# A change to a kernel

A Trainium2 kernel in Tile for eight cores. Each change is traced through the code before it is run; then its result is given, and at the end why.

## The reference

~~~python
import numpy as np
import jax
import jax.numpy as jnp
def _softmax(x, axis=-1):
    return jax.nn.softmax(x, axis=axis)
def _gelu(x):
    return jax.nn.gelu(x, approximate=True)
def _silu(x):
    return jax.nn.silu(x)
def _sigmoid(x):
    return jax.nn.sigmoid(x)
def _layernorm(x, axis=-1, eps=1e-05):
    m = jnp.mean(x, axis=axis, keepdims=True)
    v = jnp.var(x, axis=axis, keepdims=True)
    return (x - m) / jnp.sqrt(v + eps)
def _scatter_add(tgt, idx, src, axis=0):
    return tgt.at[idx].add(src)
def _segment_sum(src, seg, n):
    return jax.ops.segment_sum(src, seg, n)
kernel_name = 'mk_prb_d1_jaxref_r8_989fe9'
def setup_float32(seed: int=0):
    np.random.seed(seed)
    _w = jnp.asarray
    def _L0_attn_setup():
        import jax, jax.numpy as jnp
        import numpy as np
        H = 16
        TOPK_RATIO = 0.05
        LN_EPS = 1e-05
        def _layernorm(t, gamma, beta):
            mu = t.mean(-1, keepdims=True)
            var = t.var(-1, keepdims=True)
            return (t - mu) * jax.lax.rsqrt(var + LN_EPS) * gamma + beta
        key = jax.random.key(0)
        ks = jax.random.split(key, 4)
        B, N, C = (2, 256, 128)
        x = jax.random.normal(ks[0], (B, N, C), dtype=jnp.float32)
        Wqkv = jax.random.normal(ks[1], (3 * C, C), dtype=jnp.float32) * (1.0 / np.sqrt(C))
        Wproj = jax.random.normal(ks[2], (C, C), dtype=jnp.float32) * (1.0 / np.sqrt(C))
        return {'x': x, 'Wqkv': Wqkv, 'bqkv': jnp.zeros((3 * C,), jnp.float32), 'q_gamma': jnp.ones((C // H,), jnp.float32), 'q_beta': jnp.zeros((C // H,), jnp.float32), 'k_gamma': jnp.ones((C // H,), jnp.float32), 'k_beta': jnp.zeros((C // H,), jnp.float32), 'alpha': jnp.full((H,), 0.5, jnp.float32), 'Wproj': Wproj, 'bproj': jnp.zeros((C,), jnp.float32)}
    _L0_attn_in = _L0_attn_setup()
    def _L0_ffn_setup():
        import jax, jax.numpy as jnp
        import numpy as np
        NUM_OPS, B, T, D = (8, 8, 64, 128)
        key = jax.random.key(0)
        k1, k2, k3, k4 = jax.random.split(key, 4)
        x = jax.random.normal(k1, (B, T, D), dtype=jnp.float32)
        W = jax.random.normal(k2, (NUM_OPS, D, D), dtype=jnp.float32) * 0.02
        b = jnp.zeros((NUM_OPS, D), dtype=jnp.float32)
        logits = 0.001 * jax.random.normal(k3, (NUM_OPS,), dtype=jnp.float32)
        u = jax.random.uniform(k4, (NUM_OPS,), dtype=jnp.float32, minval=1e-06, maxval=1.0 - 1e-06)
        return {'x': x, 'W': W, 'b': b, 'logits': logits, 'u': u}
    _L0_ffn_in = _L0_ffn_setup()
    _d = {'L0_attn_x': _L0_attn_in['x'], 'L0_attn_Wqkv': _L0_attn_in['Wqkv'], 'L0_attn_bqkv': _L0_attn_in['bqkv'], 'L0_attn_q_gamma': _L0_attn_in['q_gamma'], 'L0_attn_q_beta': _L0_attn_in['q_beta'], 'L0_attn_k_gamma': _L0_attn_in['k_gamma'], 'L0_attn_k_beta': _L0_attn_in['k_beta'], 'L0_attn_alpha': _L0_attn_in['alpha'], 'L0_attn_Wproj': _L0_attn_in['Wproj'], 'L0_attn_bproj': _L0_attn_in['bproj'], 'L0_ffn_W': _L0_ffn_in['W'], 'L0_ffn_b': _L0_ffn_in['b'], 'L0_ffn_logits': _L0_ffn_in['logits'], 'L0_ffn_u': _L0_ffn_in['u']}
    _x0 = _d['L0_attn_x']
    _d['L0_attn_x'] = jax.random.normal(jax.random.fold_in(jax.random.key(0), 1), (32, 256, 128), dtype=_x0.dtype)
    del _x0
    return _d
def reference_float32(L0_attn_x, L0_attn_Wqkv, L0_attn_bqkv, L0_attn_q_gamma, L0_attn_q_beta, L0_attn_k_gamma, L0_attn_k_beta, L0_attn_alpha, L0_attn_Wproj, L0_attn_bproj, L0_ffn_W, L0_ffn_b, L0_ffn_logits, L0_ffn_u):
    def _L0_attn_ref(x, Wqkv, bqkv, q_gamma, q_beta, k_gamma, k_beta, alpha, Wproj, bproj):
        import jax, jax.numpy as jnp
        import numpy as np
        H = 16
        TOPK_RATIO = 0.05
        LN_EPS = 1e-05
        def _layernorm(t, gamma, beta):
            mu = t.mean(-1, keepdims=True)
            var = t.var(-1, keepdims=True)
            return (t - mu) * jax.lax.rsqrt(var + LN_EPS) * gamma + beta
        B, N, C = x.shape
        D = C // H
        qkv = (x @ Wqkv.T + bqkv).reshape(B, N, 3, H, D).transpose(2, 0, 3, 1, 4)
        q, k, v = (qkv[0], qkv[1], qkv[2])
        q = _layernorm(q, q_gamma, q_beta)
        k = _layernorm(k, k_gamma, k_beta)
        scores = jnp.einsum('bhnd,bhmd->bhnm', q, k) / jnp.sqrt(jnp.float32(D))
        aw = jax.nn.softmax(scores, axis=-1)
        topk = max(1, int(N * TOPK_RATIO))
        kth = jax.lax.top_k(aw, topk)[0][..., -1:]
        mask = (aw >= kth).astype(aw.dtype)
        aws = aw * mask
        aws = aws / (aws.sum(-1, keepdims=True) + 1e-08)
        o_s = jnp.einsum('bhnm,bhmd->bhnd', aws, v)
        qf = jax.nn.softmax(q, axis=-1)
        kf = jax.nn.softmax(k, axis=-1)
        kv = jnp.einsum('bhnd,bhne->bhde', kf, v)
        z = jnp.einsum('bhnd,bhd->bhn', qf, kf.sum(axis=2))
        o_l = jnp.einsum('bhnd,bhde->bhne', qf, kv) / (z[..., None] + 1e-06)
        a = jax.nn.sigmoid(alpha).reshape(1, H, 1, 1)
        o = (a * o_s + (1.0 - a) * o_l).transpose(0, 2, 1, 3).reshape(B, N, C)
        return o @ Wproj.T + bproj
    def _L0_ffn_ref(x, W, b, logits, u):
        import jax, jax.numpy as jnp
        import numpy as np
        NUM_OPS, B, T, D = (8, 8, 64, 128)
        gumbel = -jnp.log(-jnp.log(u))
        idx = jnp.argmax(jax.nn.log_softmax(logits) + gumbel)
        out = jnp.einsum('btd,de->bte', x, W[idx]) + b[idx]
        return out
    x = L0_attn_x
    xn = _layernorm(x, axis=-1)
    x = x + _L0_attn_ref(xn, L0_attn_Wqkv, L0_attn_bqkv, L0_attn_q_gamma, L0_attn_q_beta, L0_attn_k_gamma, L0_attn_k_beta, L0_attn_alpha, L0_attn_Wproj, L0_attn_bproj) + _L0_ffn_ref(xn, L0_ffn_W, L0_ffn_b, L0_ffn_logits, L0_ffn_u)
    return x
_drawn_inputs = setup_float32
def setup_float32(seed=0):
    import zlib
    import numpy as np
    out = dict(_drawn_inputs(seed))
    spreads = {'L0_attn_bqkv': (0.0, 0.1),
     'L0_attn_q_gamma': (1.0, 0.2),
     'L0_attn_q_beta': (0.0, 0.1),
     'L0_attn_k_gamma': (1.0, 0.2),
     'L0_attn_k_beta': (0.0, 0.8),
     'L0_attn_alpha': (0.5, 0.6),
     'L0_attn_bproj': (0.0, 0.1),
     'L0_ffn_b': (0.0, 0.1)}
    factors = {}
    for name, (base, spread) in spreads.items():
        noise = np.random.default_rng([zlib.crc32(name.encode()), seed]).standard_normal(out[name].shape)
        drawn = base * np.exp(spread * noise) if base else spread * noise
        out[name] = jnp.asarray(drawn.astype(out[name].dtype))
    for name, factor in factors.items():
        out[name] = (out[name] * factor).astype(out[name].dtype)
    return out
def setup_inputs():
    return {k: jnp.asarray(v).astype(jnp.bfloat16) for k, v in setup_float32(0).items()}
def reference(**inputs):
    out = reference_float32(**{k: v.astype(jnp.float32) for k, v in inputs.items()})
    return jax.tree.map(lambda v: v.astype(jnp.bfloat16), out)
~~~

## The kernel

This version passes the check below.

~~~python
import numpy as np
import ml_dtypes
import concourse.bass as bass
from concourse import mybir
F32, F16, BF16, F32R, U16 = mybir.dt.float32, mybir.dt.float16, mybir.dt.bfloat16, mybir.dt.float32r, mybir.dt.uint16
ALU = mybir.AluOpType
AF = mybir.ActivationFunctionType
AX = mybir.AxisListType
NB = 4
SCALE = 1.0 / float(np.sqrt(8.0))
EPS = 1e-5
def input_shard_spec():
    return {"L0_attn_x": (("core_a", "core_b", "hbm"), None, None)}
def kernel(tc, ins, outs):
    nc = tc.nc
    V, A, G, T, S = nc.vector, nc.scalar, nc.gpsimd, nc.tensor, nc.sync
    x, out = ins["L0_attn_x"], outs[0]
    blk = (np.arange(128)[:, None] // 8 == np.arange(128)[None, :] // 8).astype(np.float32)
    eye = np.eye(128, dtype=np.float32)
    sel = np.zeros((128, 4, 128), np.float32)
    for g in range(4):
        for j in range(4):
            for d in range(8):
                sel[32 * g + 8 * j + d, j, 32 * g + d] = 1.0
    selq = sel.copy()
    for g in range(4):
        selq[:, :, 32 * g + 16:32 * g + 24] = sel[:, :, 32 * g:32 * g + 8]
    coefs = np.repeat(np.array([-0.5, -0.5, -0.5, -0.5, 2.0 ** -14, 16.0], np.float16)[:, None], 1024, 1)
    c16 = nc.inline_tensor(np.concatenate([eye, eye - blk / 8, blk], 1).astype(np.float16), name="c16")
    cs16 = nc.inline_tensor(np.stack([sel, selq], 1).reshape(128, 1024).astype(np.float16), name="cs16")
    nexp = np.kron(np.eye(32, dtype=np.float32), -np.ones((1, 8), np.float32))
    cn16 = nc.inline_tensor(np.kron(np.eye(2, dtype=np.float32), nexp).astype(np.float16), name="cn16")
    ck16 = nc.inline_tensor(coefs, name="ck16")
    with (
        tc.sbuf_pool(name="const", bufs=1) as cp,
        tc.sbuf_pool(name="batch", bufs=2) as bp,
        tc.sbuf_pool(name="work", bufs=4) as wp,
        tc.psum_pool(name="ps", bufs=1) as pp,
        tc.tile_pool(name="dram", bufs=1, space=bass.MemoryType.DRAM) as dp,
    ):
        xts = [cp.tile([128, 2, 128], BF16, name=f"xt{b}") for b in range(NB)]
        S.dma_start(out=xts[0][:], in_=x[0].rearrange("(p t) c -> p t c", t=2))
        wq = cp.tile([128, 3, 128], BF16, name="wq")
        A.dma_start(out=wq[:], in_=ins["L0_attn_Wqkv"].rearrange("(s o) c -> o s c", s=3))
        k16 = cp.tile([128, 3, 128], F16, name="k16")
        S.dma_start(out=k16[:], in_=c16[:, :].rearrange("p (a b) -> p a b", a=3))
        ident, cmat, bmask = k16[:, 0, :], k16[:, 1, :], k16[:, 2, :]
        A.preload_act_table_set("natural_log_exp_and_others")
        rw = cp.tile([1, 640], BF16, name="rw")
        off, o = {}, 0
        for nm in ("L0_attn_bqkv", "L0_attn_q_gamma", "L0_attn_k_gamma", "L0_attn_q_beta", "L0_attn_k_beta",
                   "L0_attn_alpha", "L0_ffn_logits", "L0_ffn_u"):
            n = ins[nm].shape[0]
            off[nm] = (o, n)
            o += n
        def row(nm, lo=0, n=None):
            a, m = off[nm]
            return rw[0:1, a + lo:a + lo + (m if n is None else n)]
        def load_row(eng, nm):
            eng.dma_start(out=row(nm), in_=ins[nm][:].unsqueeze(0))
        load_row(S, "L0_attn_bqkv")
        bavg = cp.tile([128, 128], F32R, name="bavg")
        for nm in ("L0_attn_k_gamma", "L0_attn_k_beta", "L0_attn_q_gamma", "L0_attn_q_beta"):
            load_row(S, nm)
        ksel = cp.tile([128, 2, 4, 128], F16, name="ksel")
        S.dma_start(out=ksel[:], in_=cs16[:, :].rearrange("p (a j c) -> p a j c", a=2, j=4))
        for b in range(1, NB):
            S.dma_start(out=xts[b][:], in_=x[b].rearrange("(p t) c -> p t c", t=2))
        wp_ = cp.tile([128, 128], BF16, name="wp_")
        S.dma_start(out=wp_[:], in_=ins["L0_attn_Wproj"][:, :])
        kexp = cp.tile([64, 512], F16, name="kexp")
        S.dma_start(out=kexp[:], in_=cn16[:, :])
        load_row(S, "L0_attn_alpha")
        for nm in ("L0_ffn_logits", "L0_ffn_u"):
            load_row(S, nm)
        fb = cp.tile([2, 128], BF16, name="fb")
        S.dma_start(out=fb[0:1], in_=ins["L0_attn_bproj"][:].unsqueeze(0))
        epst = cp.tile([128, 1], F32, name="epst")
        V.memset(epst[:], EPS)
        onec = cp.tile([128, 1], F32, name="onec")
        V.memset(onec[:], 1.0)
        e8 = cp.tile([128, 1], BF16, name="e8")
        V.memset(e8[:], 1e-8)
        ones = cp.tile([1, 256], BF16, name="ones")
        V.memset(ones[:], 1.0)
        ones2 = cp.tile([2, 128], BF16, name="ones2")
        V.memset(ones2[:], 1.0)
        KP = cp.tile([128, 4, 256], F16, name="KP")
        QP = [cp.tile([128, 4, 256], F16, name=f"QP{b}") for b in range(2)]
        QTM = [cp.tile([128, 2, 4, 4, 32], F16, name=f"QTM{b}") for b in range(2)]
        VP = [cp.tile([128, 2, 16, 9], BF16, name=f"VP{b}") for b in range(NB)]
        KE = [[cp.tile([128, 4, 256], F16, name=f"KE{b}{g}") for g in range(4)] for b in range(2)]
        KT = [[cp.tile([128, 4, 256], F16, name=f"KT{b}{g}") for g in range(4)] for b in range(2)]
        KD = [[cp.tile([128, 4, 128], F16, name=f"KD{b}{g}") for g in range(4)] for b in range(2)]
        KN = cp.tile([128, 4, 128], F16, name="KN")
        B8 = [cp.tile([128, 2, 4, 9], F32, name=f"B8{b}") for b in range(3)]
        for t_ in B8:
            V.memset(t_[:], 3.0e38)
        idr = cp.tile([128, 2, 128], F32R, name="idr")
        def zero(t_):
            G.memset(t_[:].rearrange("p j n -> p (j n)").bitcast(F32), 0.0)
        def zero_set(b):
            G.memset(QTM[b][:], 0.0)
            if not b:
                G.memset(VP[b][:], 1.0)
            for t_ in KD[b]:
                zero(t_)
            yield
            for t_ in KE[b] + KT[b][0:2]:
                zero(t_)
            yield
            for t_ in KT[b][2:4]:
                zero(t_)
            if b:
                zero(QP[b])
                for k in (1, 2, 3):
                    G.memset(VP[k][:], 1.0)
        def set_rows(b, keys):
            for g in range(4):
                t_, (lo, n, i) = keys[b][g], (13, 1, 5) if keys is KE else (8, 5, 0)
                S.dma_start(out=t_[32 * g + lo:32 * g + lo + n], in_=ck16[i:i + n, :].rearrange("r (j n) -> r j n", j=4))
        for _ in zero_set(0):
            pass
        for keys in (KE, KT):
            set_rows(0, keys)
        zero1 = zero_set(1)
        next(zero1)
        wqk = cp.tile([128, 256], F16, name="wqk")
        bqk = cp.tile([128, 2], BF16, name="bqk")
        bqc = cp.tile([128, 2], F32, name="bqc")
        bqr = cp.tile([1, 256], F16, name="bqr")
        wv = cp.tile([128, 128], BF16, name="wv")
        gb = cp.tile([128, 4], F32, name="gb")
        pw = pp.tile([128, 512], F32, name="pw", tag="st", bufs=4)
        pc = pp.tile([128, 16], F32, name="pc", tag="st", bufs=4)
        rx = cp.tile([1, 4, 16, 8], BF16, name="rx")
        def first_consts():
            T.matmul(pw[:, 0:128], lhsT=wq[:, 0, :], rhs=cmat, start=True, stop=True)
            T.matmul(pw[:, 128:256], lhsT=wq[:, 1, :], rhs=cmat, start=True, stop=True)
            T.matmul(pw[:, 256:384], lhsT=wq[:, 2, :], rhs=ident, start=True, stop=True)
            for i in range(2):
                T.matmul(pc[:, i:i + 1], lhsT=row("L0_attn_bqkv", 128 * i, 128), rhs=ones[0:1, 0:1], start=True, stop=True)
            A.copy(out=wqk[:], in_=pw[:, 0:256])
            A.copy(out=bqk[:], in_=pc[:, 0:2])
        def more_consts():
            T.matmul(pc[:, 8:10], lhsT=cmat, rhs=bqk[:], start=True, stop=True)
            A.copy(out=bqc[:], in_=pc[:, 8:10])
            A.activation(bavg[:], bmask, AF.Copy, scale=0.125)
            V.tensor_copy(rx[:], row("L0_attn_q_gamma", 0, 32).rearrange("p (i d) -> p i d", i=4).unsqueeze(2).to_broadcast([1, 4, 16, 8]))
        def gain_consts():
            for i in range(4):
                T.matmul(pc[:, 2 + i:3 + i], lhsT=rx[0:1, i].rearrange("p a d -> p (a d)"), rhs=ones[0:1, 0:1], start=True, stop=True)
            V.tensor_copy(gb[:], pc[:, 2:6])
        def more_consts2():
            for i, c in enumerate((1.0, -1.0)):
                A.activation(idr[:, i, :], ident, AF.Copy, scale=c)
            A.copy(out=wv[:], in_=pw[:, 256:384])
            pb = pp.tile([1, 256], F32, name="pb", tag="sc", bufs=3)
            for i in range(2):
                T.matmul(pb[:, 128 * i:128 * i + 128], lhsT=bqk[:, i:i + 1], rhs=cmat, start=True, stop=True)
            A.copy(out=bqr[:], in_=pb[:])
        late = {}
        def late_consts():
            pw2 = pp.tile([128, 512], F32, name="ms", tag="st", bufs=4)
            T.matmul(pw2[:, 0:128], lhsT=wp_[:], rhs=ident, start=True, stop=True)
            wpt = cp.tile([128, 128], F32, name="wpt")
            A.copy(out=wpt[:], in_=pw2[:, 0:128])
            al = cp.tile([128, 6], F32, name="al")
            ax = cp.tile([1, 16, 8], BF16, name="ax")
            G.tensor_copy(ax[:], row("L0_attn_alpha").unsqueeze(2).to_broadcast([1, 16, 8]))
            yield 3
            pa = pp.tile([128, 32], F32, name="pa", tag="st", bufs=4)
            T.matmul(pa[:, 0:1], lhsT=ax[:].rearrange("p a d -> p (a d)"), rhs=ones[0:1, 0:1], start=True, stop=True)
            T.matmul(pa[:, 8:16], lhsT=ones[:, 0:128], rhs=row("L0_ffn_logits"), start=True, stop=True)
            T.matmul(pa[:, 16:24], lhsT=ones[:, 0:128], rhs=row("L0_ffn_u"), start=True, stop=True)
            lu = cp.tile([128, 2, 8], F32, name="lu")
            A.copy(out=lu[:].rearrange("p a b -> p (a b)"), in_=pa[:, 8:24])
            alb = cp.tile([128, 1], F32, name="alb")
            A.copy(out=alb[:], in_=pa[:, 0:1])
            yield 2
            A.activation(al[:, 0:1], alb[:], AF.Abs)
            A.activation(al[:, 2:3], alb[:], AF.Sign)
            A.activation(al[:, 1:2], al[:, 0:1], AF.Exp, scale=-1.0)
            lnu = cp.tile([128, 8], F32, name="lnu")
            A.activation(lnu[:], lu[:, 1, :], AF.Ln)
            yield 2
            lm = cp.tile([128, 8], F32, name="lm")
            V.max(out=lm[:], in_=lu[:, 0, :])
            yield 2
            A.activation(al[:, 3:4], al[:, 1:2], AF.Ln, bias=onec[:])
            A.activation(al[:, 3:4], al[:, 3:4], AF.Exp, scale=-1.0)
            el = cp.tile([128, 8], F32, name="el")
            A.activation(el[:], lu[:, 0, :], AF.Exp, bias=lm[:, 0:1], scale=-1.0)
            yield 2
            G.tensor_scalar(al[:, 3:4], al[:, 3:4], -0.5, al[:, 2:3], op0=ALU.add, op1=ALU.mult)
            G.tensor_scalar(al[:, 4:5], al[:, 3:4], 1.0, 0.5, op0=ALU.mult, op1=ALU.add)
            G.tensor_scalar(al[:, 5:6], al[:, 3:4], -1.0, 0.5, op0=ALU.mult, op1=ALU.add)
            for i, nm in ((4, "wpa"), (5, "wpn")):
                late[nm] = cp.tile([128, 128], BF16, name=nm)
                G.tensor_scalar(late[nm][:], wpt[:], al[:, i:i + 1], 1.0, op0=ALU.mult, op1=ALU.mult)
            sc = cp.tile([128, 8], F32, name="sc")
            G.tensor_tensor(sc[:], el[:], lnu[:], op=ALU.mult)
            yield 6
            sm = cp.tile([128, 8], F32, name="sm")
            V.max(out=sm[:], in_=sc[:])
            si = cp.tile([128, 8], mybir.dt.uint32, name="si")
            V.max_index(out=si[:], in_max=sm[:], in_values=sc[:])
            yield
            idx = S.value_load(si[0:1, 0:1], min_val=0, max_val=7)
            wf = cp.tile([128, 128], BF16, name="wf")
            S.dma_start(out=wf[:], in_=ins["L0_ffn_W"][bass.ds(idx, 1)].rearrange("o d e -> d (o e)"))
            S.dma_start(out=fb[1:2], in_=ins["L0_ffn_b"][bass.ds(idx, 1), :])
            late.update(wf=wf)
        st = {}
        every = [cp.tile([128, 8, 256], BF16, name=f"every{b}") for b in range(NB)]
        def fill_keys(b, dst):
            for g in range(4):
                st[b]["fill"](dst[b % 2][g], g, 0, 256, 512)
        def moments(b):
            mv = st.setdefault(b, {})["mv"] = cp.tile([128, 2, 2], F32, name=f"mv{b}")
            bs = bp.tile([128, 2, 6], F32, name="bs")
            for t in range(2):
                V.bn_stats(out=bs[:, t, :], in_=xts[b][:, t, :])
            for t in range(2):
                V.bn_aggr(out=mv[:, t, :], in_=bs[:, t, :])
        def prologue(b):
            s = st.setdefault(b, {})
            xt = xts[b]
            E0 = b == 0
            W = 1 if E0 else 2
            W1 = 1 if b == NB - 1 else 2
            W3 = 2 if b == NB - 1 else 3
            if "mv" not in s:
                moments(b)
            mv = s["mv"]
            yield W
            rs = bp.tile([128, 2], F32, name="rs")
            A.activation(rs[:], mv[:, :, 1], AF.Ln, bias=epst[:])
            A.activation(rs[:], rs[:], AF.Exp, scale=-0.5)
            yield W
            xn = bp.tile([128, 2, 128], F16, name="xn")
            if b == 1:
                nm = bp.tile([128, 2], F32, name="nm")
                A.activation(nm[:], mv[:, :, 0], AF.Copy, scale=-1.0)
                for t in range(2):
                    A.activation(nm[:, t:t + 1], nm[:, t:t + 1], AF.Copy, scale=rs[:, t:t + 1])
                for t in range(2):
                    A.activation(xn[:, t, :], xt[:, t, :], AF.Identity, bias=nm[:, t:t + 1], scale=rs[:, t:t + 1])
            for t in range(2) if b != 1 else ():
                (V if E0 else G).tensor_scalar(xn[:, t, :], xt[:, t, :], mv[:, t, 0:1], rs[:, t:t + 1], op0=ALU.subtract, op1=ALU.mult)
            yield W if b < 2 else 3
            pt = pp.tile([128, 2, 128], F16, name="pt", tag="st", bufs=4)
            xnT = s["xnT"] = bp.tile([128, 256], F16, name="xnT", bufs=4)
            for t in range(2):
                T.transpose(pt[:, t, :], xn[:, t, :], ident)
            A.copy(out=xnT[:], in_=pt[:])
            yield W
            q3 = bp.tile([128, 640], F16, name="q3")
            qk = q3[:, 0:512].rearrange("p (i n) -> p i n", i=2)
            def affine(eng, i):
                eng.tensor_scalar(qk[:, i, :], qn[:, i, :], gb[:, i:i + 1], gb[:, 2 + i:3 + i], op0=ALU.mult, op1=ALU.add)
            if E0:
                pqs, sqs, pvs, rqs, qns = {}, {}, {}, {}, {}
                for i in (1, 0):
                    pqs[i] = pp.tile([128, 256], F32, name="pq", tag="st", bufs=4)
                    T.matmul(pqs[i][:], lhsT=wqk[:, 128 * i:128 * i + 128], rhs=xnT[:], start=True, stop=True)
                for i in (1, 0):
                    sqs[i] = bp.tile([128, 256], F32R, name=f"sq{i}", bufs=1)
                    A.activation(sqs[i][:], pqs[i][:], AF.Square, bias=bqc[:, i:i + 1])
                yield W
                for i in (1, 0):
                    pvs[i] = pp.tile([128, 256], F32, name="pv", tag="sc", bufs=3)
                    T.matmul(pvs[i][:], lhsT=bavg[:], rhs=sqs[i][:], start=True, stop=True)
                for i in (1, 0):
                    rqs[i] = bp.tile([128, 256], F32, name=f"rq{i}", bufs=1)
                    A.activation(rqs[i][:], pvs[i][:], AF.Ln, bias=epst[:])
                    A.activation(rqs[i][:], rqs[i][:], AF.Exp, scale=-0.5)
                yield W
                for i in (1, 0):
                    qns[i] = bp.tile([128, 256], F32, name=f"qn{i}", bufs=1)
                    V.scalar_tensor_tensor(qns[i][:], pqs[i][:], bqc[:, i:i + 1], rqs[i][:], op0=ALU.add, op1=ALU.mult)
                    V.tensor_scalar(qk[:, i, :], qns[i][:], gb[:, i:i + 1], gb[:, 2 + i:3 + i], op0=ALU.mult, op1=ALU.add)
                yield W
            else:
                pq = pp.tile([128, 2, 256], F32, name="pq", tag="st", bufs=4)
                sq = bp.tile([128, 2, 256], F32R, name="sq", bufs=1)
                rq = bp.tile([128, 2, 256], F32, name="rq", bufs=1)
                qn = bp.tile([128, 2, 256], F32, name="qn", bufs=1)
                qc = bp.tile([128, 2, 256], F32, name="qc", bufs=1)
                for i in (1, 0):
                    T.matmul(pq[:, i, :], lhsT=wqk[:, 128 * i:128 * i + 128], rhs=xnT[:], start=True, stop=False)
                    T.matmul(pq[:, i, :], lhsT=bqr[:, 128 * i:128 * i + 128], rhs=ones[:], start=False, stop=True)
                A.activation(sq[:], pq[:], AF.Square)
                A.copy(out=qc[:], in_=pq[:])
                yield W
                pv = pp.tile([128, 2, 256], F32, name="pv", tag="st", bufs=4)
                for i in (1, 0):
                    T.matmul(pv[:, i, :], lhsT=bavg[:], rhs=sq[:, i, :], start=True, stop=True)
                A.activation(rq[:], pv[:], AF.Ln, bias=epst[:])
                A.activation(rq[:], rq[:], AF.Exp, scale=-0.5)
                yield W
                for i in (1, 0):
                    G.tensor_tensor(qn[:, i, :], qc[:, i, :], rq[:, i, :], op=ALU.mult)
                    affine(G, i)
                    if i:
                        G.tensor_scalar(q3[:, 512:640], q3[:, 256:384], -1.0, 1.0, op0=ALU.mult, op1=ALU.mult)
                    yield 1
                yield W - 1
            def pad_out(i, j0, n, eng=A):
                pz = pp.tile([128, 2, 256], F32, name="pz", tag="st", bufs=4)
                for k in range(n):
                    T.matmul(pz[:, k, :], lhsT=ksel[:, 1 - i, j0 + k, :], rhs=qk[:, i, :], start=True, stop=True)
                dst = (KP if i else QP[0])[:, j0:j0 + n, :]
                if i:
                    A.copy(out=dst, in_=pz[:, 0:n, :])
                elif eng is V:
                    V.tensor_copy(dst, pz[:, 0:n, :])
                else:
                    A.copy(out=dst, in_=pz[:, 0:n, :])
            def negate(eng, j0, n):
                eng.tensor_scalar(KN[:, j0:j0 + n, :], KP[:, j0:j0 + n, 0:128], -1.0, 1.0, op0=ALU.mult, op1=ALU.mult)
            def spread(first):
                if first:
                    for g in range(4):
                        lo = 32 * g
                        S.dma_start(out=KD[0][g][lo:lo + 8], in_=KP[lo:lo + 8, :, 128:256])
                        S.dma_start(out=KD[0][g][lo + 16:lo + 24], in_=KN[lo:lo + 8])
                for g in range(4):
                    lo = 32 * g
                    S.dma_start(out=(KE if first else KT)[0][g][lo:lo + 8], in_=KP[lo:lo + 8])
            if E0:
                pad_out(1, 0, 1)
                moments(2)
                pad_out(0, 0, 1, V)
                moments(3)
                negate(G, 0, 1)
                yield W
                pad_out(1, 1, 1)
                pad_out(0, 1, 1)
                negate(G, 1, 1)
                yield W
                pad_out(1, 2, 2)
                negate(G, 2, 2)
                spread(True)
                yield W
                pad_out(0, 2, 2)
                spread(False)
            else:
                D = dp.tile([128, 640], F16, name=f"D{b}")
                S.dma_start(out=D[:], in_=q3[:])
                def fill(dst, g, lo, c0, c1):
                    S.dma_start(out=dst[32 * g + lo:32 * g + lo + 8],
                                in_=D[32 * g:32 * g + 32, c0:c1].rearrange("(j d) n -> d j n", j=4))
                for g in range(4):
                    fill(QP[b % 2], g, 0, 0, 256)
                    fill(QP[b % 2], g, 16, 0, 256)
                for g in range(4):
                    fill(KD[b % 2][g], g, 0, 384, 512)
                    fill(KD[b % 2][g], g, 16, 512, 640)
                s["fill"] = fill
                if b == 1:
                    yield 3
                    fill_keys(b, KE)
                    set_rows(b, KE)
                    yield 2
                    fill_keys(b, KT)
                    set_rows(b, KT)
                else:
                    yield 5 if b == 2 else 2
            yield W1
            ptk = pp.tile([128, 2, 2, 128], F16, name="ptk", tag="st", bufs=4)
            for t in range(2):
                for i in range(2):
                    T.transpose(ptk[:, t, i, :], qk[:, i, 128 * t:128 * t + 128], ident)
            qtm = QTM[b % 2]
            tks = bp.tile([128, 2, 2, 128], F16, name="tks")
            A.copy(out=tks[:], in_=ptk[:])
            yield W3
            for t in range(2):
                (A.copy if E0 else G.tensor_copy)(out=qtm[:, t, :, :, 0:8].rearrange("p j g d -> p g j d"),
                                                  in_=tks[:, t, 0, :].rearrange("p (g j d) -> p g j d", g=4, j=4))
            mx = bp.tile([128, 64], F16, name="mx")
            V.tensor_reduce(mx[:], tks[:].rearrange("p t i (h d) -> p (t i h) d", d=8), axis=AX.X, op=ALU.max)
            yield W1
            pmx = pp.tile([64, 128], F16, name="pmx", tag="st", bufs=4)
            T.transpose(pmx[:], mx[:], ident)
            mxT = bp.tile([64, 128], F16, name="mxT")
            A.copy(out=mxT[:], in_=pmx[:])
            pvv = pp.tile([128, 2, 128], F32, name="pvv", tag="st", bufs=4)
            for t in range(2):
                T.matmul(pvv[:, t, :], lhsT=xnT[:, 128 * t:128 * t + 128], rhs=wv[:], start=True, stop=False)
                T.matmul(pvv[:, t, :], lhsT=ones[:, 0:128], rhs=row("L0_attn_bqkv", 256, 128), start=False, stop=True)
            vp = VP[b]
            s["vp"] = True
            A.copy(out=vp[:, :, :, 0:8], in_=pvv[:].rearrange("p t (h d) -> p t h d", d=8))
            yield 2
            pls = pp.tile([128, 2, 2, 128], F32, name="pls", tag="st", bufs=4)
            for t in range(2):
                T.matmul(pls[:, t].rearrange("p i c -> p (i c)"), lhsT=mxT[:], rhs=kexp[:, 256 * t:256 * t + 256], start=True, stop=False, skip_group_check=True)
                for i in range(2):
                    T.matmul(pls[:, t, i, :], lhsT=qk[:, i, 128 * t:128 * t + 128], rhs=ident, start=False, stop=True, skip_group_check=True)
            ex = bp.tile([128, 2, 2, 128], F16, name="ex")
            A.activation(ex[:], pls[:], AF.Exp)
            yield 2
            sk = bp.tile([128, 2, 16], F32, name="sk")
            h4 = bp.tile([128, 2, 16, 4], F32, name="h4", bufs=1)
            h2 = bp.tile([128, 2, 16, 2], F32, name="h2", bufs=1)
            exk = ex[:, :, 1, :].rearrange("p t (h d) -> p t h d", d=8)
            G.tensor_tensor(h4[:], exk[:, :, :, 0:4], exk[:, :, :, 4:8], op=ALU.add)
            G.tensor_tensor(h2[:], h4[:, :, :, 0:2], h4[:, :, :, 2:4], op=ALU.add)
            G.tensor_tensor(sk[:], h2[:, :, :, 0], h2[:, :, :, 1], op=ALU.add)
            pe = pp.tile([128, 2, 128], F16, name="pe", tag="st", bufs=4)
            for t in range(2):
                T.transpose(pe[:, t, :], ex[:, t, 0, :], ident)
            eqT = bp.tile([128, 256], F16, name="eqT")
            A.copy(out=eqT[:], in_=pe[:])
            yield W3
            A.activation(sk[:], sk[:], AF.Ln)
            A.activation(sk[:], sk[:], AF.Exp, scale=-1.0)
            yield W1
            kf = bp.tile([128, 2, 16, 8], F16, name="kf")
            for t in range(2):
                G.tensor_tensor(kf[:, t], ex[:, t, 1, :].rearrange("p (h d) -> p h d", d=8),
                                sk[:, t, :].unsqueeze(2).to_broadcast([128, 16, 8]), op=ALU.mult)
            yield W3
            pkv = pp.tile([128, 144], F32, name="pkv", tag="st", bufs=4)
            for t in range(2):
                T.matmul(pkv[:], lhsT=kf[:, t].rearrange("p h d -> p (h d)"), rhs=vp[:, t].rearrange("p h d -> p (h d)"), start=(t == 0), stop=(t == 1))
            kvs = bp.tile([128, 16, 9], F32, name="kvs")
            A.copy(out=kvs[:].rearrange("p h d -> p (h d)"), in_=pkv[:])
            yield W1
            kvb = bp.tile([128, 128], BF16, name="kvb")
            ks = bp.tile([128, 1], F32, name="ks")
            ksb = bp.tile([128, 128], F16, name="ksb")
            G.tensor_scalar(ks[:], kvs[:, 0, 8:9], 1.0, 1e-6, op0=ALU.mult, op1=ALU.add)
            G.tensor_tensor(kvb[:].rearrange("p (h d) -> p h d", d=8), kvs[:, :, 0:8], bmask.rearrange("p (h d) -> p h d", d=8), op=ALU.mult)
            G.tensor_scalar(ksb[:], bmask, ks[:], 1.0, op0=ALU.mult, op1=ALU.mult)
            yield W3
            pl = pp.tile([128, 2, 256], F32, name="pl", tag="st", bufs=4)
            T.matmul(pl[:, 0, :], lhsT=kvb[:], rhs=eqT[:], start=True, stop=True)
            T.matmul(pl[:, 1, :], lhsT=ksb[:], rhs=eqT[:], start=True, stop=True)
            rl = bp.tile([128, 256], F32, name="rl", bufs=1)
            A.activation(rl[:], pl[:, 1, :], AF.Ln)
            A.activation(rl[:], rl[:], AF.Exp, scale=-1.0)
            pls = bp.tile([128, 256], F32, name="pls", bufs=1)
            A.copy(out=pls[:], in_=pl[:, 0, :])
            yield 2
            ol = s["ol"] = bp.tile([128, 256], BF16, name="ol", bufs=3)
            G.tensor_tensor(ol[:], pls[:], rl[:], op=ALU.mult)
        U = {}
        NU = 4 * NB
        NH = 4 * NU
        def pairs(n):
            u, g = divmod(n, 4)
            if u == NU - 1:
                return [(g // 2, g % 2 * 2 + k) for k in range(2)]
            return [(0, g), (1, g)]
        def diff(n, cnt=2):
            if n < 8 and cnt == 2:
                diff(n, 1)
                diff(n + 1, 1)
                return
            pd = pp.tile([128, 2, 2, 128], F32, name="dd", tag="st", bufs=4)
            for k in range(cnt):
                u = (n + k) // 4
                b, j = divmod(u, 4)
                for h, (t, g) in enumerate(pairs(n + k)):
                    q, lo = QP[b % 2][:, j, 128 * t:128 * t + 128], 32 * g
                    if cnt == 1:
                        T.matmul(pd[:, k, h, :], lhsT=q[lo:lo + 8], rhs=KP[lo:lo + 8, j, 128:256], start=True, stop=False, skip_group_check=True)
                        T.matmul(pd[:, k, h, :], lhsT=q[lo:lo + 8], rhs=KN[lo:lo + 8, j, :], start=False, stop=True, skip_group_check=True)
                    else:
                        T.matmul(pd[:, k, h, :], lhsT=q, rhs=KD[b % 2][g][:, j, :], start=True, stop=True, skip_group_check=True)
            r = wp.tile([128, cnt, 2, 128], F32R, name=f"r{cnt}", bufs=4)
            A.activation(r[:], pd[:, 0:cnt], AF.Relu)
            for k in range(cnt):
                U["r", n + k] = r[:, k]
        def scores(n):
            u, g = divmod(n, 4)
            b, j = divmod(u, 4)
            if g == 0:
                U[u] = dict(m8=wp.tile([128, 2, 4, 16], F32, name="m8"), es={})
            ps = U[u]["ps", g] = pp.tile([128, 2, 256], F32, name="sc", tag="sc", bufs=3)
            for h, (t, g) in enumerate(pairs(n)):
                q, lo = QP[b % 2][:, j, 128 * t:128 * t + 128], 32 * g
                if u < 2:
                    T.matmul(ps[:, h, :], lhsT=q[lo:lo + 8], rhs=KP[lo:lo + 8, j, :], start=(h == 0), stop=(n < 2), skip_group_check=True)
                else:
                    T.matmul(ps[:, h, :], lhsT=q, rhs=KE[b % 2][g][:, j, :], start=(h == 0), stop=False, skip_group_check=True)
            r = U.pop(("r", n), None)
            for i in range(2 if r is not None else 0):
                T.matmul(ps[:, :, 128 * i:128 * i + 128], lhsT=idr[:, i, :], rhs=r, start=False, stop=True, skip_group_check=True)
        def topk(n, other=()):
            u, g = divmod(n, 4)
            ps, m8, b8 = U[u].pop(("ps", g)), U[u]["m8"], B8[u % 3]
            other = iter(other)
            full = n < 2
            w = 256 if full else 128
            s2 = wp.tile([128, 2, w], F32, name=f"s2{w}", bufs=2 if full else 4)
            if full:
                V.memset(b8[:, :, g, 1:9], -3.0e38)
            tg = list(enumerate(pairs(n)))
            for h, (t, g) in tg:
                V.max(out=m8[:, t, g, 0:8], in_=ps[:, h, 0:w])
                if n < NH - 1:
                    next(other, None)
            for h, (t, g) in tg:
                V.match_replace(out=s2[:, h, :], in_to_replace=m8[:, t, g, 0:8], in_values=ps[:, h, 0:w], imm_value=-3.0e38)
                next(other, None)
            for h, (t, g) in tg if not full else ():
                V.max(out=b8[:, t, g, 1:9], in_=ps[:, h, 128:256])
                next(other, None)
            for h, (t, g) in tg:
                V.max(out=m8[:, t, g, 8:16], in_=s2[:, h, :])
                next(other, None)
            for _ in other:
                pass
        def stats(u, t0=0, t1=2):
            b, j = divmod(u, 4)
            row_ = QTM[b % 2][:, t0:t1, j]
            n = 4 * (t1 - t0)
            m8, b8 = U[u]["m8"][:], B8[u % 3][:]
            mn = wp.tile([128, n, 2, 7], F32, name="mn")
            av = bass.AP(m8.tensor, m8.offset + 64 * t0 + 11, [list(m8.ap[0]), [16, n], [1, 2], [-1, 7]])
            bv = bass.AP(b8.tensor, b8.offset + 36 * t0, [list(b8.ap[0]), [9, n], [0, 2], [1, 7]])
            V.tensor_tensor(mn[:], av, bv, op=ALU.min)
            v1 = U[u]["m8"][:, t0:t1, :, 0]
            V.tensor_scalar(row_[:, :, :, 13], v1, -0.0625, None, op0=ALU.mult)
            yield
            vw = wp.tile([128, t1 - t0, 4, 2], F32, name="vw")
            V.tensor_reduce(vw[:].rearrange("p t g c -> p (t g) c"), mn[:], axis=AX.X, op=ALU.max)
            yield
            V.scalar_tensor_tensor(row_[:, :, :, 12], v1, 0.0625, row_[:, :, :, 13], op0=ALU.mult, op1=ALU.max)
            V.tensor_copy(row_[:, :, :, 8:10], vw[:])
            yield
            V.tensor_tensor(row_[:, :, :, 10:12], vw[:], row_[:, :, :, 8:10], op=ALU.subtract)
        def stats_t(u, t0=0, t1=2):
            b, j = divmod(u, 4)
            qtm = QTM[b % 2]
            n = t1 - t0
            pqa = pp.tile([128, n, 128], F16, name="pqa", tag="st", bufs=4)
            for t in range(t0, t1):
                T.transpose(pqa[:, t - t0, :], qtm[:, t, j].rearrange("p g r -> p (g r)"), ident)
            qa = U[u]["qa", t0] = wp.tile([128, 128 * n], F16, name=f"qa{n}", bufs=3 if n == 2 else 2)
            A.copy(out=qa[:], in_=pqa[:].rearrange("p t n -> p (t n)"))
        def keys_by_queries(n, dst, keys):
            u, g = divmod(n, 4)
            b, j = divmod(u, 4)
            for h, (t, g) in enumerate(pairs(n)):
                kp = keys[b % 2][g][:, j, :]
                if u == NU - 1:
                    for mh in range(2):
                        T.matmul(dst[:, h, 128 * mh:128 * mh + 128], lhsT=kp[:, 128 * mh:128 * mh + 128], rhs=U[u]["qa", t][:], start=True, stop=True)
                else:
                    T.matmul(dst[:, h, :], lhsT=kp[:, 128 * h:128 * h + 128], rhs=U[u]["qa", 0][:], start=True, stop=True)
        def wexp(n):
            u, g = divmod(n, 4)
            pE = pp.tile([128, 2, 256], F32, name="st", tag="st", bufs=4)
            keys_by_queries(n, pE, KE)
            e = wp.tile([128, 2, 256], F16, name="e", bufs=16)
            A.activation(e[:], pE[:], AF.Exp, scale=SCALE)
            U[u]["es"][g] = [e]
        def wsel_(n, on_dve, tag="st"):
            u, g = divmod(n, 4)
            pT = pp.tile([128, 2, 256], F32, name=tag, tag=tag, bufs=4 if tag == "st" else 3)
            keys_by_queries(n, pT, KT)
            em = wp.tile([128, 2, 256], F16, name="em", bufs=12)
            e = U[u]["es"][g][0]
            if on_dve is None:
                U[u]["es"][g].append(em)
                return lambda: V.scalar_tensor_tensor(em[:], pT[:], 0.0, e[:], op0=ALU.is_ge, op1=ALU.mult)
            elif on_dve:
                V.scalar_tensor_tensor(em[:], pT[:], 0.0, e[:], op0=ALU.is_ge, op1=ALU.mult)
            else:
                sg = wp.tile([128, 2, 256], U16, name="sg", bufs=6)
                A.activation(sg[:], pT[:], AF.Sign)
                G.tensor_tensor(em[:].bitcast(U16), e[:].bitcast(U16), sg[:], op=ALU.mult)
            U[u]["es"][g].append(em)
        def av_mm(n, passes=(0, 1)):
            u, g = divmod(n, 4)
            b, j = divmod(u, 4)
            assert "vp" in st[b]
            if "av" not in st[b]:
                st[b]["av"] = pp.tile([128, 2, 16, 9], F32, name="av", tag="av", bufs=1)
                st[b]["first"] = True
            av, es = st[b]["av"], U[u]["es"][g]
            for k in passes:
                for h, (t, gg) in enumerate(pairs(n)):
                    head = 4 * gg + j
                    for mh in range(2):
                        if u == NU - 1:
                            lhsT, tt = es[k][:, h, 128 * mh:128 * mh + 128], t
                        else:
                            lhsT, tt = es[k][:, mh, 128 * h:128 * h + 128], h
                        if n >= NH - 2:
                            if "last" not in st[b]:
                                st[b]["last"] = pp.tile([128, 4, 9], F32, name="avl", tag="st", bufs=4)
                                st[b]["first"] = True
                            at = st[b]["last"][:, gg, :]
                        else:
                            at = av[:, tt, head, :]
                        dst, rhs = (at, VP[b][:, mh, head, :]) if k else (at[:, 8:9], e8[:])
                        T.matmul(dst, lhsT=lhsT, rhs=rhs, start=st[b].pop("first", False), stop=k == 1 and mh == 1, skip_group_check=True)
        def epilogue(b, cc):
            s = st[b]
            tail = b == NB - 1
            pf = None
            def proj_pre():
                nonlocal pf
                pf = pp.tile([128, 2, 128], F32, name="pf", tag="st", bufs=4)
                for t in range(2):
                    T.matmul(pf[:, t, :], lhsT=s["xnT"][:, 128 * t:128 * t + 128], rhs=late["wf"][:], start=(t == 0), stop=False, skip_group_check=True)
                    T.matmul(pf[:, t, :], lhsT=ident, rhs=xts[b][:, t, :], start=False, stop=False, skip_group_check=True)
                    T.matmul(pf[:, t, :], lhsT=ones2[:], rhs=fb[:], start=False, stop=b >= NB - 2, skip_group_check=True)
            def linear(dst, t, start):
                T.matmul(dst, lhsT=s["ol"][:, 128 * t:128 * t + 128], rhs=late["wpn"][:], start=start, stop=False, skip_group_check=True)
            def send(fin):
                sender(b, cc, fin)
            if b >= NB - 2:
                proj_pre()
                pre = bp.tile([128, 2, 128], F32, name="pre")
                A.copy(out=pre[:], in_=pf[:])
                yield
            av = s["av"]
            rd = bp.tile([128, 2, 16], F32, name="rd", bufs=1)
            o1 = bp.tile([128, 2, 16, 8], BF16, name="o1", bufs=1)
            oT = bp.tile([128, 2, 128], BF16, name="oT")
            fin = bp.tile([128, 2, 128], BF16, name="fin")
            def recip(t0, t1):
                A.activation(rd[:, t0:t1], av[:, t0:t1, :, 8], AF.Ln)
                A.activation(rd[:, t0:t1], rd[:, t0:t1], AF.Exp, scale=-1.0)
            def turn(po, t, dst):
                T.matmul(dst, lhsT=o1[:, t].rearrange("p h d -> p (h d)"), rhs=ident, start=True, stop=True, skip_group_check=True)
            if tail:
                avj, rdj, o1j = (x_.rearrange("p t (g j) d -> p t g j d", j=4) for x_ in (av[:], rd[:].unsqueeze(3), o1[:]))
                parts = ((0, slice(0, 4)), (1, slice(0, 3)))
                for t, js in parts:
                    r_ = rdj[:, t, :, js, 0]
                    A.activation(r_, avj[:, t, :, js, 8], AF.Ln)
                    A.activation(r_, r_, AF.Exp, scale=-1.0)
                yield
                avl = s["last"]
                pfs = [pp.tile([128, 128], F32, name="pf", tag="st", bufs=4) for _ in range(2)]
                for t in range(2):
                    linear(pfs[t][:], t, True)
                yield
                for t, js in parts:
                    V.tensor_tensor(o1j[:, t, :, js], avj[:, t, :, js, 0:8], rdj[:, t, :, js].to_broadcast([128, 4, js.stop, 8]), op=ALU.mult)
                V.reciprocal(rdj[:, 1, :, 3, 0], avl[:, :, 8])
                V.tensor_tensor(o1j[:, 1, :, 3], avl[:, :, 0:8], rdj[:, 1, :, 3].to_broadcast([128, 4, 8]), op=ALU.mult)
                for t in range(2):
                    po = pp.tile([128, 128], F32, name="po", tag="st", bufs=4)
                    turn(None, t, po[:])
                    A.copy(out=oT[:, t], in_=po[:])
                for t in range(2):
                    T.matmul(pfs[t][:], lhsT=oT[:, t], rhs=late["wpa"][:], start=False, stop=True, skip_group_check=True)
                    V.tensor_tensor(fin[:, t], pfs[t][:], pre[:, t], op=ALU.add)
                send(fin)
                return
            recip(0, 2)
            an = bp.tile([128, 2, 16, 8], F32, name="an", bufs=1)
            A.copy(out=an[:], in_=av[:, :, :, 0:8])
            yield
            G.tensor_tensor(o1[:], an[:], rd[:].unsqueeze(3).to_broadcast([128, 2, 16, 8]), op=ALU.mult)
            yield
            yield
            po = pp.tile([128, 2, 128], F32, name="po", tag="st", bufs=4)
            for t in range(2):
                turn(po, t, po[:, t])
            A.copy(out=oT[:], in_=po[:])
            yield
            if b == NB - 2:
                pf = pp.tile([128, 2, 128], F32, name="pf", tag="st", bufs=4)
            else:
                proj_pre()
            for t in range(2):
                linear(pf[:, t, :], t, b == NB - 2 and t == 0)
                T.matmul(pf[:, t, :], lhsT=oT[:, t], rhs=late["wpa"][:], start=False, stop=True, skip_group_check=True)
            if b == NB - 2:
                yield
                V.tensor_tensor(fin[:], pf[:], pre[:], op=ALU.add)
            else:
                A.copy(out=fin[:], in_=pf[:])
            send(fin)
        def sender(b, cc, fin):
            cc.remote_dma_broadcast_einops(every[b][:], fin[:].rearrange("p t c -> p (t c)"), remote_sem=cc.sems[b], repeat="R p f -> S p R f")
            cc.wait_inc(cc.sems[b], 16, acquire=[every[b][:]])
            S.dma_start(out=out.rearrange("(r b) (p t) c -> b p r (t c)", b=NB, t=2)[b], in_=every[b][:])
        LU = NU - 1
        e_at, t_at, a_at = {}, {}, {}
        for n in range(4 * LU - 8):
            e_at.setdefault(n + (7 if n < 40 else 6 if n < 48 else 5), []).append(n)
            t_at.setdefault(n + (9 if n < 40 else 7 if n < 48 else 6), []).append(n)
        for n in range(4 * LU - 12):
            a_at.setdefault(max(n + (12 if n < 40 else 10 if n < 48 else 9), 16 * (n // 16) + 14), []).append(n)
        for tab, rows in (
            (e_at, ((57, (52,)), (58, (53, 54)), (59, (55,)), (61, (56, 57, 58, 59)))),
            (t_at, ((58, (52,)), (59, (53, 54)), (60, (55,)), (61, (56,)))),
            (a_at, ((60, (48, 49)), (61, (50, 51)), (62, (52, 53)))),
        ):
            for k, what in rows:
                tab.setdefault(k, []).extend(what)
        with (
            tc.manual_schedule(),
            tc.collective(replica_groups=[list(range(8))], shared_outs=[e[:] for e in every], sems=NB) as cc,
        ):
            pro0, pro1 = prologue(0), prologue(1)
            for k in range(9):
                next(pro0)
                if k == 1:
                    first_consts()
                if k == 3:
                    more_consts()
                    next(pro1)
                if k == 5:
                    gain_consts()
                if k == 7:
                    scores(0)
                    more_consts2()
                    next(zero1)
                    next(pro1)
                if k == 8:
                    scores(1)
                    next(zero1, None)
                    diff(2)
            diff(4)
            due = {}
            gens = [[pro0, 0], [pro1, 0]]
            for i in range(NH):
                u, g = divmod(i, 4)
                if i + 2 < NH:
                    scores(i + 2)
                for b in (2, 3):
                    if i == 16 * b - 27:
                        gens.append([prologue(b), i])
                if i in (23, 39):
                    fill_keys(i // 16 + 1, KE)
                if i in (26, 42):
                    fill_keys(i // 16 + 1, KT)
                if i in (28, 44):
                    gens.append([epilogue(i // 16 - 1, cc), i])
                if i == 50:
                    epi2 = epilogue(2, cc)
                if i in (50, 58, 59, 60, 61, 62):
                    next(epi2, None)
                if i == 4:
                    gens.append([late_consts(), i])
                if i % 2 and i + 6 < NH:
                    diff(i + 5)
                for item in list(gens):
                    if item[1] == i:
                        try:
                            step = next(item[0]) or 1
                            item[1] = i + (1 if item[0] is pro1 and i < 8 else step)
                        except StopIteration:
                            gens.remove(item)
                if g == 0 and u:
                    topk(i, stats(u - 1))
                elif u == LU and g == 2:
                    topk(i, stats(u, 0, 1))
                else:
                    topk(i)
                for f in due.pop(i, []):
                    f()
                if i == 52:
                    epi = epilogue(NB - 1, cc)
                    next(epi)
                for n in e_at.get(i, []):
                    wexp(n)
                for n in t_at.get(i, []):
                    if i % 16 == 2 and i > 16:
                        due.setdefault(i + 2, []).append(wsel_(n, None))
                    else:
                        wsel_(n, False)
                for a in a_at.get(i, []):
                    av_mm(a)
                if u == LU:
                    if g == 0:
                        stats_t(u - 1)
                    elif g == 2:
                        stats_t(u, 0, 1)
                        wsel_(4 * LU - 3, False, "sc")
                    elif g == 3:
                        for n in range(56, 60):
                            av_mm(n, (0,))
                        wexp(4 * LU)
                        wexp(4 * LU + 1)
                        av_mm(54)
                        av_mm(55)
                elif g == (0 if u > 12 else 1 if u > 10 else 2) and u:
                    stats_t(u - 1)
            for gen, _ in gens:
                for _ in gen:
                    pass
            n0 = 4 * LU
            for _ in stats(LU, 1, 2):
                pass
            for _ in epi2:
                pass
            wsel_(n0, True)
            stats_t(LU, 1, 2)
            wsel_(n0 - 2, False, "sc")
            wsel_(n0 + 1, True)
            wexp(n0 + 2)
            wexp(n0 + 3)
            wsel_(n0 - 1, True, "sc")
            wsel_(n0 + 2, True, "sc")
            av_mm(56, (1,))
            for n in (60, 61):
                av_mm(n, (0,))
            wsel_(n0 + 3, True, "sc")
            for n in (57, 60, 61, 59, 58):
                av_mm(n, (1,))
            next(epi)
            for n in (n0 + 2, n0 + 3):
                av_mm(n, (0,))
            next(epi)
            for n in (n0 + 2, n0 + 3):
                av_mm(n, (1,))
            for _ in epi:
                pass
~~~

## The check

Each version is built for the chip and then run in the instruction-level simulator with its race detector on. The run must end, and the outputs must be finite and agree with the reference within bounds. A version can fail by a data race, a semaphore race, a deadlock, NaN or inf, wrong values, a read of memory that it has not written, or a refusal by the build. The simulator fills memory that was never written with NaN and refuses most reads of bytes that still belong to an earlier tile. Tile gives a tile its slot at its first write; tiles of one tag take their slots in the order in which the code first writes them, while other ready work may be reordered; a deadlock over slots is found when the kernel is built.

## Change 1, to the kernel above

~~~diff
--- before.py
+++ after.py
@@ -689,10 +689,10 @@
         LU = NU - 1
         e_at, t_at, a_at = {}, {}, {}
         for n in range(4 * LU - 8):
-            e_at.setdefault(n + (7 if n < 40 else 6 if n < 48 else 5), []).append(n)
-            t_at.setdefault(n + (9 if n < 40 else 7 if n < 48 else 6), []).append(n)
+            e_at.setdefault(n + (6 if n < 16 else 7 if n < 40 else 6 if n < 48 else 5), []).append(n)
+            t_at.setdefault(n + (7 if n < 16 else 9 if n < 40 else 7 if n < 48 else 6), []).append(n)
         for n in range(4 * LU - 12):
-            a_at.setdefault(max(n + (12 if n < 40 else 10 if n < 48 else 9), 16 * (n // 16) + 14), []).append(n)
+            a_at.setdefault(max(n + (10 if n < 16 else 12 if n < 40 else 10 if n < 48 else 9), 16 * (n // 16) + 14), []).append(n)
         for tab, rows in (
             (e_at, ((57, (52,)), (58, (53, 54)), (59, (55,)), (61, (56, 57, 58, 59)))),
             (t_at, ((58, (52,)), (59, (53, 54)), (60, (55,)), (61, (56,)))),
@@ -787,7 +787,7 @@
                         wexp(4 * LU + 1)
                         av_mm(54)
                         av_mm(55)
-                elif g == (0 if u > 12 else 1 if u > 10 else 2) and u:
+                elif g == (0 if u > 12 else 1 if u > 10 or u < 5 else 2) and u:
                     stats_t(u - 1)
             for gen, _ in gens:
                 for _ in gen:
~~~

### Trace

1. Diff, in order.
 - `e_at`: for n<16, `wexp(n)` moves from i=n+7 to n+6 (tag "st", tile `e` with 16 bufs, reads `KE[0]` and `qa`).
 - `t_at`: for n<16, `wsel_` moves from n+9 to n+7 (tag "st", `em` with 12 bufs, `sg`, reads `KT[0]`).
 - `a_at`: for n<16, `av_mm` moves from n+12 to n+10, still at least 14 for that batch.
 - `stats_t(u - 1)` for u=1..4 moves from g==2 to g==1, i=4u+1 (reads `QTM[0]`, writes `pqa` and `qa`). No shape or operand changes.

2. Is `qa` made before its first reader? `stats_t(0)` runs at i=5, `wexp(0)` at 6. `stats_t(1)` is at 9, `wexp(4)` at 10. `stats_t(3)` is at 17, `wexp(12)` at 18. At the boundary u=5 keeps g==2, so `stats_t(4)` is at 22 and `wexp(16)` at 23. Each lookup of `U[u]["qa", 0]` finds its key, with one trip to spare.

3. Are the `QTM` columns complete when `stats_t(0)` transposes them at i=5? Columns 8..13 come from `topk(i, stats(u - 1))` at i=4; its trailing `for _ in other` exhausts the generator. Columns 0..7 come from prologue 0. Nine `next(pro0)` calls stop at the yield after `negate(G, 1, 1)`. At i=0 it runs `spread(True)`, at i=1 `spread(False)`, at i=2 the `ptk` transposes and `tks`, then `yield W3` with W3=3. So at i=5 `A.copy` writes `qtm[:, t, :, :, 0:8]`. The generator loop precedes the `stats_t` at the foot of the same trip, so the write comes first by one position in the code, and Tile adds the ACT-to-PE dependency. There is no slack left, but the order holds.

4. Are `KE[0]` and `KT[0]` filled? Both spreads are issued by i=1 and `set_rows(0, keys)` before the loop; first readers are i=6 and i=7. Their later overwrites, `fill_keys(2, ...)` at i=23 and 26, follow the last reads: `wexp(15)` at 21, `wsel_(15)` at 22.

5. Does each `av_mm` find two entries in `es`? `es[0]` is made at n+6, `es[1]` at n+7, use is at n+10 or 14. At i=14 the list is n=0..4, n=0 first, so `start` still goes to the first matmul of `av`. `"vp"` is set by prologue 0 at i=6. The last of batch 0 is `av_mm(15)` at 25, before `epilogue(0)` at 28; batch 1 still opens at 30.

6. The deferred case: `i % 16 == 2 and i > 16` hits i=18, now with n=11 instead of n=9. The lambda runs at i=20, writing `em` and reading `pT`. `av_mm(11)` is at max(21,14)=21, after it. `e` for n=11 was written at 17.

7. Can that held `pT` close a slot cycle? It occupies one of four "st" slots from 18 until the DVE reaches the lambda at 20, so later PE writers may stall. DVE work ahead of it is `topk(18)` to `topk(20)` and `stats(4)`. `scores(20)` is issued at the top of i=18, before `pT`, and its `diff` at i=15. A prologue `mx` in that window would read a `tks` from at least two trips earlier (W3), whose `ptk` predates `pT`. `late_consts` puts its `V.max` calls at i=11 and 21. Nothing before the lambda needs a later "st" slot.

8. Other slot holders: `pE`, the ordinary `pT` and `pqa` have their ACT reader right behind the PE writer, so moving them adds no backward edge. The moved `stats_t` waits on DVE work from i=4u.

9. Ring depth: `e` is live longest for n=0, i=6 to 14, nine tiles of 16. `em` from 7 to 14 is eight of 12. `qa` has 3 bufs: `qa` of u=3 at 17 takes the slot of u=0, last read by `wsel_(3)` at 10. All are shorter than before or equal.

10. Numerically, the same matmuls, thresholds and exponentials run; only positions in the queues change. The `av` accumulation still has one `start`, and columns 0..7 plus the denominator receive each term once.

11. Weighing: no fault found. The riskiest new access is `T.transpose` of `qtm` at i=5, closed by the `A.copy` into columns 0:8 earlier in that trip. The forecast is a pass.

Verdict before the run: it passes the check (chance of passing: 90 in 100).

### Result

The version gave wrong values.

~~~text
AssertionError: relative error 5.192454e-02 > 2e-2
assert 0.05192454387007758 < 0.02
~~~

## Trying a fix

The message reports a relative error of 5.192454e-02 against 2e-2, with no missing key and no unwritten read. Step 3 miscounts prologue 0. After nine `next(pro0)`, i=0 issues `spread(True)` and i=1 `spread(False)`; `yield W1` is 2 for b=0, so `ptk` and `tks` come at i=3. `yield W3` is 3, so columns 0:8 of `qtm` are written at i=6. The changed `elif` with `u < 5` puts `stats_t(0)` at i=5, where it transposes the zeros of `zero_set(0)`. Unit 0 then weighs and selects keys without its queries. The repair must transpose unit 0 at i=6 or later. `wexp(0)` precedes `stats_t` within a trip, so it must move to i=7. Units 1 to 3 are transposed from i=9 and may keep the change.

~~~diff
--- before.py
+++ after.py
@@ -690,5 +690,5 @@
         e_at, t_at, a_at = {}, {}, {}
         for n in range(4 * LU - 8):
-            e_at.setdefault(n + (6 if n < 16 else 7 if n < 40 else 6 if n < 48 else 5), []).append(n)
+            e_at.setdefault(n + (6 if 4 <= n < 16 else 7 if n < 40 else 6 if n < 48 else 5), []).append(n)
             t_at.setdefault(n + (7 if n < 16 else 9 if n < 40 else 7 if n < 48 else 6), []).append(n)
         for n in range(4 * LU - 12):
@@ -788,5 +788,5 @@
                         av_mm(54)
                         av_mm(55)
-                elif g == (0 if u > 12 else 1 if u > 10 or u < 5 else 2) and u:
+                elif g == (0 if u > 12 else 1 if u > 10 or 1 < u < 5 else 2) and u:
                     stats_t(u - 1)
             for gen, _ in gens:
~~~

At i=6 the generator's `A.copy` writes columns 0:8 before `stats_t(0)` reads them. `wexp(0)` to `wexp(3)` run at i=7 to 10, each ahead of its `wsel_` in the same trip, so the `es` order holds. At i=10 `wexp(3)` and `wexp(4)` share a trip, with both `qa` tiles made. No tile ring grows beyond its count. The remaining risk is a slot cycle from the denser "st" uses, but each except the held `pT` of step 7 is read by ACT promptly. A pass is expected. Chance of passing: 91 in 100.

The patched version was refused by the build.

~~~text
(TensorTensor: I-659)Source Kernel "test_kernel:timed_kernel"File "kernel.py",line 577 [ERROR] [NCC_EBIR039] Integer operation mult with dtype uint16 not supported on Pool engine - This operation/dtype combination is not supported on Pool engine. Bitwise ops (and, or, xor, not) are only supported on DVE for 32-bit integers. abs_value_int is a unary op and not valid for TensorTensor.
~~~

### A second try, on top of the first

The build refused the version, so this run shows nothing of the values. It neither confirms nor refutes the first cause, and its two edits stay. The new message names a TensorTensor, I-659, at line 577, with operation mult and dtype uint16 on the Pool engine. Counting back from the diff's line 689, `LU = NU - 1`, line 577 is the `G.tensor_tensor` in `wsel_`, which multiplies the `bitcast(U16)` view of `e` and `sg` as integers. Neither the change nor the first patch wrote that line; why the earlier versions got past it is not shown. The repair here is to supply the same factor of 0 or 1 in a floating dtype. `Sign` into an F16 `sg` gives -1, 0 or 1, and a `Relu` turns -1 into 0, as the unsigned output did. Moving the product to `V` would alter the DVE queue instead.

~~~diff
--- before.py
+++ after.py
@@ -573,7 +573,8 @@
                 V.scalar_tensor_tensor(em[:], pT[:], 0.0, e[:], op0=ALU.is_ge, op1=ALU.mult)
             else:
-                sg = wp.tile([128, 2, 256], U16, name="sg", bufs=6)
+                sg = wp.tile([128, 2, 256], F16, name="sg", bufs=6)
                 A.activation(sg[:], pT[:], AF.Sign)
-                G.tensor_tensor(em[:].bitcast(U16), e[:].bitcast(U16), sg[:], op=ALU.mult)
+                A.activation(sg[:], sg[:], AF.Relu)
+                G.tensor_tensor(em[:], e[:], sg[:], op=ALU.mult)
             U[u]["es"][g].append(em)
         def av_mm(n, passes=(0, 1)):
~~~

`e` times 1 or 0 is exact in F16, and `e` should stay finite because row 13 takes off the row's maximum. `sg` keeps 2 bytes per element, so the SBUF total is unchanged. `pT` is still released after `Sign`, and the added `Relu` waits only on `sg`, so it adds no slot cycle. The main risk is a further refusal hidden behind this one, or a value error in the first patch that the build has not let show. Chance of passing: 84 in 100.

The patched version passed the check.

The run confirms both patches together, not on a chip; neither was shown to pass alone. The late transpose cures the timing fault, and the F16 `Relu` replaces the refused integer product. The price is that `stats_t(0)` and `wexp(0)` to `wexp(3)` go back to their old trips, plus one more ACT instruction per such mask. "must transpose unit 0 at i=6 or later" is too strong: a shorter yield after `tks` could bring the copy to i=5.

## Why change 1 failed

Tile orders accesses by program order, so a transpose written in an earlier trip than the copy into its source keeps the older bytes, here the zeros of `G.memset(QTM[b][:], 0.0)`. Before the change `g==2` put that transpose behind the copy. A chip would compute the same wrong values (not run). The refusal of the first try is a separate matter: by its message, Pool takes no integer mult of uint16.

The trace in hindsight. Step 3 went wrong. It wrote "at i=2 the `ptk` transposes and `tks`", taking the `yield W1` as 1. The printed line is `W1 = 1 if b == NB - 1 else 2`; the step had picked the right access and the right question, and substituting b=0 there would have decided it.

Step 11 repeated the error by closing its riskiest access with a copy "earlier in that trip". Step 5's `"vp"` at i=6 is also off: `s["vp"] = True` follows a further `yield W1`, so it comes at 8, still before the first `av_mm` at 14. Step 10's claim that only queue positions change fails too, since the moved read takes zeros instead of queries. Step 9's closing sentence is false as well: for n=0, `e` lived from 7 to 14 before the change (eight tiles, then nine) and `em` from 9 to 14 (six, then eight), which is harmless with 16 and 12 bufs. In the patched version `e` of n=0 starts at 7 again.

The uint16 product stood in the kernel before the change and met no refusal in the runs shown until the first try. The trace of the change had no reason to look there, and the runs do not show why the refusal came only then.

To carry over. When a consumer moves one trip earlier in a hand schedule driven by generators, evaluate every yield value for that batch up to the producer and compare trip numbers. A buffer zeroed beforehand turns a read placed too early into finite wrong values.
